# A change to a kernel

A Trainium2 kernel in raw Bass. Each change is traced through the code before it is run; then its result is given, and at the end why.

## The inputs

From the reference program:

~~~python
kernel_name = 'mk_adaln_ffn_d1_seqx_r2_9d275b'
~~~

The reference program's inputs, by name, type and shape:

~~~text
x: float32 [16, 512, 512]
fside_16xSxS_0: float32 [16, 512, 512]
cond_64: float32 [16, 64]
mask_BxS_bk0: bool [16, 512]
L0_cond_g_in: float32 [512]
L0_cond_null_attn_bias: float32 [16]
L0_cond_Wq: float32 [512, 1024]
L0_cond_Wkv: float32 [512, 128]
L0_cond_Wo: float32 [1024, 512]
L0_cond_g_out: float32 [512]
L0_ffn_norm_weight: float32 [512]
L0_ffn_router_weight: float32 [16, 512]
L0_ffn_router_bias: float32 [16]
L0_ffn_fc1_weight: float32 [16, 2048, 512]
L0_ffn_fc1_bias: float32 [16, 2048]
L0_ffn_fc2_weight: float32 [16, 512, 2048]
L0_ffn_fc2_bias: float32 [16, 512]
~~~

## The kernel

This version passes the check below. Parts that the changes do not touch are left out, as marked.

~~~python
from contextlib import ExitStack
import concourse.bass as bass
import concourse.mybir as mybir
from concourse.alu_op_type import AluOpType as ALU
F32 = mybir.dt.float32
F32R = mybir.dt.float32r
BF16 = mybir.dt.bfloat16
I32 = mybir.dt.int32
U32 = mybir.dt.uint32
U8 = mybir.dt.uint8
I16 = mybir.dt.int16
U16 = mybir.dt.uint16
ACT = mybir.ActivationFunctionType
AX_X = mybir.AxisListType.X
P = 128
B, S, D = 16, 512, 512
H, DH = 16, 64
E, F = 16, 2048
N = B * S
NT = N // P
QT = S // P
KD = D // P
# ... lines 23 to 33 left out
DEPTH = 7
# ... lines 35 to 46 stand in the diff
    "max_ready": 1, "max_kept": 1, "alpha_ready": 1, "probs_ready": 4, "pT_turned": 4, "pT_hi_done": 4,
    "pT_done": 4, "sum_kept": 1, "sum_ready": 1, "inv_ready": 1, "weight_ready": 1, "weight_turned": 1,
    "weight_copied": 1, "pv_ready": 2, "pv_scaled": 2, "old_scaled": 2, "o_ready": 2, "oT_hi_done": 2,
# ... lines 50 to 54 left out
    def __init__(self, eng, sem, base=0):
        self.eng, self.sem, self.base, self.n = eng, sem, base, 0
# ... lines 57 to 64 left out
def f32(ap):
    return ap.bitcast(F32)
def spread(ap, shape):
    return ap.unsqueeze(len(ap.shape)).to_broadcast(shape)
def alone(eng, passed):
    eng.sem_inc(passed, 1)
def make_lists(nc, ctx, io, keep):
    with ExitStack() as scope:
        def sb(name, shape, dt=F32):
            return scope.enter_context(nc.sbuf_tensor("lists_" + name, shape, dt))
        def sem(name):
            return ctx.enter_context(nc.semaphore("lists_" + name))
# ... lines 77 to 83 left out
        rank_k, pairs, key_tile, bias_tile, diag, query_tile, carry, junk = (
# ... lines 85 to 91 stand in the diff
            @block.sync
            def _(sp):
                sp.dma_start(mask8[:, :], io["mask"].to_broadcast([P, N])).then_inc(mask_in, 16)
                sp.dma_start(g_col[:, :], io["g_in"]).then_inc(gain_in, 16)
                sp.dma_start(keep["wkv_raw"], io["wkv"]).then_inc(raw_in[0], 16)
                for a in range(2):
                    sp.dma_start(keep["wq_raw"][a], io["wq"][:, a * KD // 2:(a + 1) * KD // 2, :]).then_inc(raw_in[1], 16)
                for group in keep["signals"].values():
                    for signal in group:
                        sp.sem_inc(signal, 1)
            @block.gpsimd
            def _(pool):
                ident = keep["ident"]
                pool.iota(slot[:, :], [[P, 2]], base=0, channel_multiplier=1,
                          allow_small_or_imprecise_dtypes=True).then_inc(slots_done, 1)
                pool.iota(query_tile, [[1, NT], [0, QT]], base=0, channel_multiplier=0,
                          allow_small_or_imprecise_dtypes=True).then_inc(iotas_done, 1)
                pool.iota(key_tile, [[QT, B], [0, QT], [1, QT]], base=0, channel_multiplier=0,
                          allow_small_or_imprecise_dtypes=True).then_inc(iotas_done, 1)
                pool.iota(bias_tile, [[0, B], [QT, QT], [1, QT]], base=0, channel_multiplier=0,
                          allow_small_or_imprecise_dtypes=True).then_inc(iotas_done, 1)
                pool.iota(diag, [[0, B], [1, QT], [-1, QT]], base=0, channel_multiplier=0,
                          allow_small_or_imprecise_dtypes=True).then_inc(iotas_done, 1)
                pool.memset(ident[:, :], 0.0).then_inc(ident_done, 1)
                pool.memset(keep["causal"][:, :, :], 0.0).then_inc(ident_done, 1)
                pool.memset(keep["half"][:, :], -0.5).then_inc(ident_done, 1)
                pool.wait_ge(ident_done, 3)
                pool.affine_select(out=ident[:, :], in_=ident[:, :], compare_op=ALU.not_equal, fill=1.0,
                                   base=0, pattern=[[-1, P]], channel_multiplier=1).then_inc(ident_done, 1)
# ... lines 121 to 144 stand in the diff
                step.inc(nc.vector.memset(zero[:, :], 0.0))
# ... lines 146 to 201 left out
def attend(nc, ctx, io, keep):
    with ExitStack() as scope:
        def sb(name, shape, dt=F32):
            return scope.enter_context(nc.sbuf_tensor("attend_" + name, shape, dt))
        signals = keep["signals"]
        cleared = [s for name in list(ATTEND_SIGNALS)[:CLEARED] for s in signals[name]]
        def sem(name):
            return signals[name][0]
        def sems(name, n):
            return signals[name]
# ... lines 212 to 218 stand in the diff
        kT_hi, kT_lo = sb("kT_hi", [P, 2, P], F32R), sb("kT_lo", [P, 2, P], F32R)
        v_hi, v_lo = sb("v_hi", [P, 3 * DH], F32R), sb("v_lo", [P, 3 * DH], F32R)
        q = sb("q", [P, H, DH])
# ... lines 222 to 235 left out
        oT_hi, oT_lo = sb("oT_hi", [P, KO, P], F32R), sb("oT_lo", [P, KO, P], F32R)
# ... lines 237 to 264 stand in the diff
            sems(n, 2) for n in ("q_ready", "q_kept", "q_turned", "qT_hi_done", "qT_done"))
        null_ready, null_summed, max_begun = sem("null_ready"), sem("null_summed"), sem("max_begun")
        hide_ready = sem("hide_ready")
        bias_ready, scored, biased, tile_max = (
            sems(n, 4) for n in ("bias_ready", "scored", "biased", "tile_max"))
# ... lines 270 to 273 left out
        sum_kept, sum_ready, inv_ready, weight_ready, weight_turned, weight_copied = (
# ... lines 275 to 284 left out
        lists_out, kl_in = sem("lists_out"), sem("kl_in")
# ... lines 286 to 291 stand in the diff
            if eng is nc.sync and isinstance(row, int) and row == 0 and column in (0, 4):
                return eng.value_load(keep["kl_i"][0:1, 0, column:column + 1], min_val=least, max_val=most)
            return eng.value_load(keep["kl"][0:1, bass.ds(row * KCOLS + column, 1)], min_val=least, max_val=most)
# ... lines 295 to 306 left out
        def is_last(edge, on, o):
            return edge and on(o) and not on(o + 1)
# ... lines 309 to 316 left out
        def done(eng, signal, n):
            eng.wait_ge(signal, n + 2)
        def free(eng, signal, n):
            eng.wait_ge(signal, n + 1)
        with nc.Block() as block:
            @block.sync
# ... lines 323 to 333 stand in the diff
                    free(sp, biased[c], n)
                    sp.dma_start(bias[:, c * GH:(c + 1) * GH, :],
                                 io["bias"][bass.ds(at * P, P), c * GH * P:(c + 1) * GH * P]
                                 .rearrange("p (h j) -> p h j", h=GH)).then_inc(bias_in[c], 16)
                def weights_out(n):
                    sp.wait_ge(weight_in, n * 32 + 1)
# ... lines 340 to 366 left out
                def store(n):
                    at = number(sp, n, 5, NT)
# ... lines 369 to 371 left out
                def load_constants():
# ... lines 373 to 377 left out
                    sp.dma_start(keep["router_wT"][:, :, :], io["router_wT"]).then_inc(keep["const_in"], 16)
                def share_list():
                    sp.wait_ge(keep["lists_done"], 1)
                    sp.dma_start(keep["kl_dram"].rearrange("(a p) c -> p a c", p=P), keep["kl_i"][:, :, :]).then_inc(lists_out, 16)
                    sp.wait_ge(lists_out, 17)
# ... lines 383 to 389 stand in the diff
                        load_query(j)
# ... lines 391 to 406 left out
                    if on(-2):
# ... lines 408 to 413 stand in the diff
            @block.gpsimd
            def _(pool):
                def root(n, variance, scale, out, ready, steps, signal):
                    done(pool, ready, n)
                    alone(pool, passed)
                    nc.gpsimd.tensor_scalar(out, variance, scale, EPS, ALU.mult, ALU.add).then_inc(steps, 1)
                    done(pool, steps, n)
                    nc.gpsimd.tensor_tensor(out, out, half[:, :], ALU.pow).then_inc(signal, 1)
                def shift(n, out, mean, r, ready, signal):
                    done(pool, ready, n)
# ... lines 424 to 436 stand in the diff
                    shift(n, o_b[:, :], o_mv[:, 0:1], o_r[:, :], o_root, o_scale)
# ... lines 438 to 507 left out
                def turn(j, on, upto, edge):
# ... lines 509 to 514 left out
                    if on(-7):
# ... lines 516 to 523 stand in the diff
                        add_new(j - 5, 1)
# ... lines 525 to 528 left out
                    if on(-2):
                        mask_tile(j - 2)
                    if on(-2):
# ... lines 532 to 541 stand in the diff
                        gain(j - 6)
                    if on(-3):
# ... lines 544 to 549 stand in the diff
            @block.scalar
            def _(act):
                def copy(n, out, source, ready, signal):
                    done(act, ready, n)
                    nc.scalar.activation(out, source, ACT.Copy).then_inc(signal, 1)
# ... lines 555 to 577 stand in the diff
                    done(act, k_turned, n)
                    nc.scalar.activation(kT_hi[0:DH, 0, :], b_kT[0:DH, 0:P], ACT.Copy)
                    nc.scalar.activation(kT_hi[DH:P, 1, :], b_kT[DH:P, 0:P], ACT.Copy).then_inc(kT_hi_done, 1)
                def value_parts(n):
                    free(act, pv_ready[0], n)
                    free(act, pv_ready[1], n)
                    copy(n, v_hi[:, DH:2 * DH], kkv[:, 2 * DH:3 * DH], kv_kept, v_hi_done)
# ... lines 585 to 591 stand in the diff
                    copy(n, flat(qT_hi[:, 4 * a:4 * a + 4, :]), b_qT[a][:, :], q_turned[a], qT_hi_done[a])
# ... lines 593 to 618 left out
                    nc.scalar.activation(y_sq[:, :], y, ACT.Square, accum_out=y_ms[:, :]).then_inc(y_squared, 1)
# ... lines 620 to 634 stand in the diff
                def turn(j, on, upto, edge):
# ... lines 636 to 659 left out
                    if on(-3) and not is_last(edge, on, -3):
# ... lines 661 to 676 stand in the diff
# ... lines 677 to 695 left out
            def _(dve):
                def rest(n, out, source, hi, ready, signal):
                    done(dve, ready, n)
                    nc.vector.tensor_tensor(out, source, f32(hi), ALU.subtract).then_inc(signal, 1)
                def stats(n, source, st, mv, steps, signal):
# ... lines 701 to 703 left out
# ... lines 704 to 723 stand in the diff
                    nc.vector.tensor_tensor(kT_lo[DH:P, 1, :], b_kT[DH:P, 0:P], f32(kT_hi[DH:P, 1, :]), ALU.subtract)\
# ... lines 725 to 807 left out
                def other_places():
                    step = Count(dve, keep["setup_step"], keep["steps"])
# ... lines 810 to 824 stand in the diff
                                            ALU.subtract).then_inc(wo_done, 1)
# ... lines 826 to 834 left out
                def turn(j, on, upto, edge):
                    if edge and on(0) and 0 < j < 3:
# ... lines 837 to 844 stand in the diff
# ... lines 845 to 849 left out
                    if is_last(edge, on, -5):
                        logits_elsewhere(j - 8)
                        at = number(dve, j - 7, 5, NT)
# ... lines 853 to 860 left out
                    if on(-4):
                        scale_new(j - 4, 1, is_last(edge, on, -4))
                    if is_last(edge, on, -4):
# ... lines 864 to 872 stand in the diff
# ... lines 873 to 897 left out
# ... lines 898 to 907 stand in the diff
# ... lines 908 to 915 left out
                    if on(-7) and not is_last(edge, on, -5):
                        at = number(dve, j - 7, 5, NT)
# ... lines 918 to 923 left out
            def _(pe):
                def turned(n, out, source, parts, ready, signal):
                    done(pe, ready, n)
# ... lines 927 to 939 stand in the diff
                                       (keep["wkv_hi"][:, k, :], keep["wkv_lo"][:, k, :]), k == 0, k == KD - 1)
                    last.then_inc(kv_ready, 1)
                def keys_turned(n):
# ... lines 943 to 949 stand in the diff
                        last = matmul3(nc, b_q[a][:, :], (qx_hi[:, k, :], qx_lo[:, k, :]),
                                       (keep["wq_hi"][:, k, cols], keep["wq_lo"][:, k, cols]), k == 0, k == KD - 1)
                    last.then_inc(q_ready[a], 1)
# ... lines 953 to 998 left out
# ... lines 999 to 1005 stand in the diff
                            pe.wait_ge(biased[0], upto(-3))
                            pe.wait_ge(biased[1], upto(-3))
                            pe.wait_ge(kv_kept, upto(-2))
                        pe.wait_ge(kT_done, upto(-2))
                        scores(j - 2, 0)
# ... lines 1011 to 1017 stand in the diff
# ... lines 1018 to 1028 left out
                    if on(-2):
                        if edge:
                            pe.wait_ge(biased[1], upto(-3))
                            pe.wait_ge(kv_kept, upto(-2))
# ... lines 1033 to 1047 stand in the diff
                            pe.wait_ge(pv_scaled[1], upto(-4))
                        pe.wait_ge(q_kept[0], upto(-1))
                        queries_turned(j - 1, 0)
# ... lines 1051 to 1059 stand in the diff
                    if on(-7):
# ... lines 1061 to 1076 left out
                    if on(-3):
                        if edge:
                            pe.wait_ge(pv_scaled[1], upto(-4))
                            pe.wait_ge(q_kept[0], upto(-1))
                        pe.wait_ge(qT_done[0], upto(-1))
                        products(j - 3, 1)
                    if on(0):
# ... lines 1084 to 1091 stand in the diff
                            pe.wait_ge(xnT_copied, upto(-7))
                            pe.wait_ge(pT_done[0], upto(-3))
                        pe.wait_ge(biased[2], upto(-2))
# ... lines 1095 to 1097 left out
                    if on(-2):
                        if edge:
# ... lines 1100 to 1110 stand in the diff
                        pe.wait_ge(logits_kept, upto(-7))
                        probs_turned(j - 2, 2)
                    if is_last(edge, on, -2):
                        pe.wait_ge(biased[0], upto(-2))
                        pe.wait_ge(biased[1], upto(-2))
# ... lines 1116 to 1134 left out
                    if on(0):
                        if edge:
                            pe.wait_ge(q_kept[0], upto(-1))
# ... lines 1138 to 1140 left out
                    if on(-2):
# ... lines 1142 to 1148 stand in the diff
                        project(j - 4, bank[0], range(5, KO))
                turns(pe, turn)
        with nc.Block() as block:
            @block.sync
            def _(sp):
                for s in cleared[0::5]:
                    sp.sem_clear(s)
            @block.gpsimd
            def _(pool):
                for s in cleared[1::5]:
                    pool.sem_clear(s)
            @block.scalar
            def _(act):
                for s in cleared[2::5]:
                    act.sem_clear(s)
            @block.vector
            def _(dve):
                for s in cleared[3::5]:
                    dve.sem_clear(s)
            @block.tensor
            def _(pe):
                for s in cleared[4::5]:
                    pe.sem_clear(s)
def route_and_experts(nc, ctx, io, keep):
    HALF = CAP // 2
# ... lines 1174 to 1189 left out
    with ExitStack() as scope:
        scope.enter_context(nc.allow_low_precision(reason="counts are whole numbers up to 1024"))
        def sb(name, shape, dt=F32):
            return scope.enter_context(nc.sbuf_tensor("experts_" + name, shape, dt))
        def sem(name):
            return ctx.enter_context(nc.semaphore("experts_" + name))
# ... lines 1196 to 1249 left out
        rank_g, low, greater, rest, equal = lg, val, val, mirror, key
# ... lines 1251 to 1272 left out
        same_i, same, before = p1_copy[:, 0:P].bitcast(I32), p1_copy[:, P:2 * P], p5_copy[:, 0:P]
# ... lines 1274 to 1810 left out
                def shift(a):
                    soft.wait()
                    t = tiles(a, 4)
                    nc.vector.tensor_tensor(gate[:, t, :], rows_lg[:, t, :], spread(row_max[:, t], [P, NT // 4, E]),
                                            ALU.subtract).then_inc(shifted, 1)
# ... lines 1816 to 1873 left out
                step.inc(nc.vector.tensor_copy(ident_r[:, :], keep["ident"][:, :]))
# ... lines 1875 to 2117 left out
                def keep_going(times, out):
                    for _ in range(times):
                        nc.tensor.matmul(out[:, 0:3 * P], same_r, whole, start=True, stop=True)
# ... lines 2121 to 2181 left out
                        last = nc.tensor.transpose(target[:, at:at + P], rows[:, c, k * P:(k + 1) * P], keep["ident"][:, :])
# ... lines 2183 to 2234 left out
def program(nc, io):
    ctx = ExitStack()
    with ctx:
        def sb(name, shape, dt=F32):
            return ctx.enter_context(nc.sbuf_tensor(name, shape, dt))
        keep = {
            "ident": sb("ident", [P, P]),
            "logits": sb("logits", [P, NT + 1, E]),
            "unseen": sb("unseen_tiles", [P, NT]),
            "xn_filled": ctx.enter_context(nc.semaphore("xn_filled")),
            "xn_dram": nc.dram_tensor("xn_dram", [(NT + 1) * P, D], F32).ap(),
            "meta_dram": nc.dram_tensor("meta_dram", [N, E], F32).ap(),
            "weight_dram": nc.dram_tensor("weight_dram", [4 * KO, P], F32).ap(),
            "kl_dram": nc.dram_tensor("kl_dram", [NPAIR, KCOLS], I32).ap(),
        }
        with ExitStack() as scope:
            def sa(name, shape, dt=F32):
                return scope.enter_context(nc.sbuf_tensor(name, shape, dt))
            keep |= {
# ... lines 2254 to 2267 left out
                "rows": sa("rows_y_xn", [P, 2, D]),
# ... lines 2269 to 2274 stand in the diff
                "raw_in": [scope.enter_context(nc.semaphore(n)) for n in ("wkv_in", "wq_in")],
            }
            weights = keep["rows"][:, :, :].rearrange("p a d -> p (a d)")
# ... lines 2278 to 2283 stand in the diff
            keep["signals"] = {}
            for at, (name, n) in enumerate(ATTEND_SIGNALS.items()):
                holder = scope if at < CLEARED else ctx
                keep["signals"][name] = [holder.enter_context(nc.semaphore(f"attend_{name}{k}")) for k in range(n)]
# ... lines 2288 to 2290 left out
def kernel(x, fside_16xSxS_0, cond_64, mask_BxS_bk0, L0_cond_g_in, L0_cond_null_attn_bias, L0_cond_Wq,
# ... lines 2292 to 2297 left out
    wkv = a(L0_cond_Wkv)
    wk, wv = wkv[:, :DH], wkv[:, DH:]
    cond = a(cond_64)
    w1 = a(L0_ffn_fc1_weight).reshape(E, FT // 2, 2, P, 2, 2, P).transpose(0, 1, 6, 2, 4, 5, 3)
    w1 = w1.reshape(E * FT // 2, P, 4, 2 * P)[:, :, [2, 0, 1, 3], :]
# ... lines 2303 to 2308 stand in the diff
        "wkv": np.concatenate([wk, wk, wv], 1).reshape(KD, P, 3 * DH).transpose(1, 0, 2),
        "wo": a(L0_cond_Wo).reshape(H, DH, D).reshape(KO, P, D).transpose(1, 0, 2),
# ... lines 2311 to 2324 left out
    io = {name: nc.dram_tensor("in_" + name, v.shape, mybir.dt.from_np(v.dtype), kind="ExternalInput").ap()
          for name, v in arrays.items()}
    io["out"] = nc.dram_tensor("out", (N, D), F32, kind="ExternalOutput").ap()
# ... lines 2328 to 2330 left out
~~~

## The check

Each version is built for the chip and then run in the instruction-level simulator with its race detector on. The run must end, and the outputs must be finite and agree with the reference within bounds. A version can fail by a data race, a semaphore race, a deadlock, NaN or inf, wrong values, a read of memory that it has not written, or a refusal by the build. The simulator fills memory that was never written with NaN and refuses most reads of bytes that still belong to an earlier tile. The race detector takes semaphore waits and drains, with what follows from them, as order. Queue order serves between TensorE's matmuls and transposes, except in the row-tile case below; on another engine it does not order a compute instruction's write after an earlier compute instruction's read, whatever the distance. It also counts as data races, when nothing orders them, two engines on one PSUM bank and 32-partition quadrant, reads included; two matmuls from different row tiles of one tiling mode into one bank and quadrant; and two Pool instructions in which different Q7 cores both read or both write the same 16 partitions, the cores being counted from each operand's start partition. A wait on an engine's compute instruction covers its earlier compute instructions. Most reads of SBUF or PSUM bytes last written under another tensor's name are refused, padding included.

## Change 1, to the kernel above

~~~diff
--- before.py
+++ after.py
@@ -35,12 +35,12 @@
 PIECES = 16
 NPAIR = 256
 EP = E + 2
-CLEARED = 54
+CLEARED = 50
 ATTEND_SIGNALS = {
-    "k_in": 1, "q_in": 1, "xn_out": 1, "bias_in": 4, "weight_out": 1, "weight_in": 1, "k_half": 1, "k_stats": 1,
-    "k_rooted": 1, "k_root": 1, "k_scale": 1, "k_normed": 1, "q_half": 1, "q_stats": 1, "q_rooted": 1, "q_root": 1,
-    "q_scale": 1, "q_normed": 1, "o_half": 1, "o_stats": 1, "o_rooted": 1, "o_root": 1, "o_scale": 1,
-    "y_normed": 1, "kx_turned": 1, "kx_hi_done": 1, "kx_done": 1, "qx_turned": 1, "qx_hi_done": 1, "qx_done": 1,
+    "k_in": 1, "kt_in": 1, "q_in": 1, "qt_in": 1, "xn_out": 1, "bias_in": 4, "weight_out": 1, "weight_in": 1, "k_half": 1,
+    "k_stats": 1, "k_rooted": 1, "k_root": 1, "q_half": 1, "q_stats": 1, "q_rooted": 1, "q_root": 1,
+    "o_half": 1, "o_stats": 1, "o_rooted": 1, "o_root": 1, "o_scale": 1,
+    "y_normed": 1, "kx_hi_done": 1, "kx_done": 1, "qx_hi_done": 1, "qx_done": 1,
     "kv_ready": 1, "kv_kept": 1, "k_turned": 1, "kT_hi_done": 1, "kT_done": 1, "v_hi_done": 1, "v_done": 1,
     "q_ready": 2, "q_kept": 2, "q_turned": 2, "qT_hi_done": 2, "qT_done": 2, "null_ready": 1, "null_summed": 1,
     "max_begun": 1, "hide_ready": 1, "bias_ready": 4, "scored": 4, "biased": 4, "tile_max": 4, "max_found": 1,
@@ -85,7 +85,8 @@
             keep[n] for n in ("rank_k", "pairs", "key_tile", "bias_tile", "off_diag", "query_tile", "carry", "junk"))
         seen_pair = pairs.rearrange("p (t k) -> p t k", k=QT)
         g_col, raw_in = keep["g_col"], keep["raw_in"]
-        mask_in, gain_in = sem("mask_in"), sem("gain_in")
+        mean_by = sb("mean_by", [P, KD, P])
+        mask_in, gain_in, mean_by_done = sem("mask_in"), sem("gain_in"), sem("mean_by_done")
         iotas_done, slots_done, ident_done = sem("iotas_done"), sem("slots_done"), sem("ident_done")
         hidden_done = sem("hidden_done")
         with nc.Block() as block:
@@ -121,24 +122,37 @@
                 pool.affine_select(out=keep["causal"][:, 1, :], in_=keep["causal"][:, 1, :],
                                    compare_op=ALU.is_ge, fill=MASKED, base=0, pattern=[[-1, P]],
                                    channel_multiplier=1).then_inc(ident_done, 1)
+                pool.memset(mean_by[:, :, :], 1.0 / D).then_inc(mean_by_done, 1)
+                pool.wait_ge(mean_by_done, 1)
+                pool.wait_ge(gain_in, 16)
+                nc.gpsimd.tensor_tensor(mean_by[:, :, :], mean_by[:, :, :], spread(g_col[:, :], [P, KD, P]), ALU.mult)\
+                    .then_inc(mean_by_done, 1)
                 pool.memset(keep["logits"][:, :, :], 0.0).then_inc(ident_done, 1)
                 pool.wait_ge(ident_done, 6)
+                pool.wait_ge(mean_by_done, 2)
+            @block.tensor
+            def _(pe):
+                pe.wait_ge(ident_done, 4)
+                for _ in range(40):
+                    nc.tensor.transpose(keep["banks"][1][:, 0:P], keep["ident"][:, :], keep["ident"][:, :])
+                pe.wait_ge(mean_by_done, 2)
+                pe.wait_ge(raw_in[1], 32)
+                for a in (1, 0):
+                    for k in range(KD):
+                        last = nc.tensor.matmul(keep["mean_q"][a], mean_by[:, k, :], keep["wq_raw"][k // 2][:, k % 2, a * 512:(a + 1) * 512],
+                                                start=k == 0, stop=k == KD - 1)
+                    last.then_inc(keep["mean_done"], 1)
+                pe.wait_ge(raw_in[0], 16)
+                for k in range(KD):
+                    last = nc.tensor.matmul(keep["mean_kv"], mean_by[:, k, :], keep["wkv_raw"][:, k, :], start=k == 0, stop=k == KD - 1)
+                last.then_inc(keep["mean_done"], 1)
+                pe.wait_ge(keep["mean_done"], 3)
             @block.scalar
             def _(act):
                 act.wait_ge(mask_in, 16)
                 nc.scalar.activation(keep["hidden"][:, 0:NT, :], mask8[:, :].rearrange("p (t j) -> p t j", j=P),
                                      ACT.Copy, bias=MASKED, scale=-MASKED).then_inc(hidden_done, 1)
-                act.wait_ge(gain_in, 16)
-                act.wait_ge(raw_in[0], 16)
-                for k in range(KD):
-                    nc.scalar.activation(keep["wkv_hi"][:, k, :], keep["wkv_raw"][:, k, :], ACT.Copy, scale=g_col[:, k:k + 1])\
-                        .then_inc(keep["hi_done"], 1)
-                act.wait_ge(raw_in[1], 32)
-                for k in range(KD // 2):
-                    nc.scalar.activation(keep["wq_hi"][:, k, :], keep["wq_raw"][0][:, k, :], ACT.Copy, scale=g_col[:, k:k + 1])\
-                        .then_inc(keep["hi_done"], 1)
                 act.wait_ge(hidden_done, 1)
-                act.wait_ge(keep["hi_done"], KD + KD // 2)
             @block.vector
             def _(dve):
                 step = Count(dve, keep["setup_step"])
@@ -212,7 +226,7 @@
         def flat(ap):
             return ap.rearrange("p a b -> p (a b)")
         k_x, q_x = sb("k_x", [P, D]), sb("q_x", [P, D])
-        k_n, q_n = sb("k_n", [P, D]), sb("q_n", [P, D])
+        k_t, q_t = sb("k_t", [P, KD, P]), sb("q_t", [P, KD, P])
         kx_hi, kx_lo = sb("kx_hi", [P, KD, P], F32R), sb("kx_lo", [P, KD, P], F32R)
         qx_hi, qx_lo = sb("qx_hi", [P, KD, P], F32R), sb("qx_lo", [P, KD, P], F32R)
         kkv = sb("kkv", [P, 3 * DH])
@@ -237,28 +251,25 @@
         y, xn = keep["rows"][:, 0, :], keep["rows"][:, 1, :]
         y_sq = sb("y_sq", [P, D], BF16)
         xnT = sb("xnT", [P, KD, P])
-        k_st, k_mv, k_r, k_b = sb("k_st", [P, 6]), sb("k_mv", [P, 2]), sb("k_r", [P, 1]), sb("k_b", [P, 1])
-        q_st, q_mv, q_r, q_b = sb("q_st", [P, 6]), sb("q_mv", [P, 2]), sb("q_r", [P, 1]), sb("q_b", [P, 1])
+        k_st, k_mv, k_r = sb("k_st", [P, 6]), sb("k_mv", [P, 2]), sb("k_r", [P, 1])
+        q_st, q_mv, q_r = sb("q_st", [P, 6]), sb("q_mv", [P, 2]), sb("q_r", [P, 1])
         o_st, o_mv, o_r, o_b = sb("o_st", [P, 6]), sb("o_mv", [P, 2]), sb("o_r", [P, 1]), sb("o_b", [P, 1])
         y_ms, y_r = sb("y_ms", [P, 1]), sb("y_r", [P, 1])
-        bank = [scope.enter_context(nc.psum_tensor(f"attend_bank{n}", [P, 512], F32)) for n in range(8)]
-        b_qx, b_kx, b_kv, b_kT = bank[5], bank[4], bank[0], bank[0]
+        bank = keep["banks"]
+        b_kv, b_kT = bank[0], bank[0]
         b_q, b_qT = (bank[6], bank[5]), (bank[6], bank[3])
         b_s = bank[0], bank[0], bank[7], bank[5]
         b_pT = bank[7], bank[2], bank[1], bank[3]
         b_pv = bank[2], bank[6]
         b_o, b_w, b_xnT, b_lg = bank[4], bank[5], bank[7], bank[1]
-        k_in, q_in, xn_out = sem("k_in"), sem("q_in"), sem("xn_out")
+        k_in, kt_in, q_in, qt_in, xn_out = sem("k_in"), sem("kt_in"), sem("q_in"), sem("qt_in"), sem("xn_out")
         bias_in = sems("bias_in", 4)
         weight_out, weight_in = sem("weight_out"), sem("weight_in")
-        k_half, k_stats, k_rooted, k_root, k_scale, k_normed = (
-            sem(n) for n in ("k_half", "k_stats", "k_rooted", "k_root", "k_scale", "k_normed"))
-        q_half, q_stats, q_rooted, q_root, q_scale, q_normed = (
-            sem(n) for n in ("q_half", "q_stats", "q_rooted", "q_root", "q_scale", "q_normed"))
+        k_half, k_stats, k_rooted, k_root = (sem(n) for n in ("k_half", "k_stats", "k_rooted", "k_root"))
+        q_half, q_stats, q_rooted, q_root = (sem(n) for n in ("q_half", "q_stats", "q_rooted", "q_root"))
         o_half, o_stats, o_rooted, o_root, o_scale, y_normed = (
             sem(n) for n in ("o_half", "o_stats", "o_rooted", "o_root", "o_scale", "y_normed"))
-        kx_turned, kx_hi_done, kx_done = sem("kx_turned"), sem("kx_hi_done"), sem("kx_done")
-        qx_turned, qx_hi_done, qx_done = sem("qx_turned"), sem("qx_hi_done"), sem("qx_done")
+        kx_hi_done, kx_done, qx_hi_done, qx_done = sem("kx_hi_done"), sem("kx_done"), sem("qx_hi_done"), sem("qx_done")
         kv_ready, kv_kept, k_turned, kT_hi_done, kT_done, v_hi_done, v_done = (
             sem(n) for n in ("kv_ready", "kv_kept", "k_turned", "kT_hi_done", "kT_done", "v_hi_done", "v_done"))
         q_ready, q_kept, q_turned, qT_hi_done, qT_done = (
@@ -286,6 +297,8 @@
         CONSTANTS = 9
         ident, half = keep["ident"], keep["half"]
         wo_raw = spread_w[:, :, :, :].rearrange("p w g q -> p (w g q)").rearrange("p (k d) -> p k d", d=D)
+        def half_wq(a):
+            return slice(a * 512, (a + 1) * 512)
         def half_wo(a):
             return slice(a * KO // 2, (a + 1) * KO // 2)
         def number(eng, row, column, most, least=0):
@@ -323,11 +336,17 @@
             def _(sp):
                 def load_key(n):
                     at = number(sp, n, 0, NT - 1)
-                    free(sp, k_normed, n)
+                    free(sp, k_half, n)
                     sp.dma_start(k_x[:, :], io["x"][bass.ds(at * P, P), :]).then_inc(k_in, 16)
+                def load_key_rows(n):
+                    at = number(sp, n, 0, NT - 1)
+                    free(sp, kx_done, n)
+                    sp.dma_start(k_t[:, :, :].rearrange("p k t -> p (k t)"), io["xT"][bass.ds(at * P, P), :]).then_inc(kt_in, 16)
                 def load_query(n):
                     at = number(sp, n, 4, NT - 1)
-                    free(sp, q_normed, n)
+                    free(sp, qx_done, n)
+                    sp.dma_start(q_t[:, :, :].rearrange("p k t -> p (k t)"), io["xT"][bass.ds(at * P, P), :]).then_inc(qt_in, 16)
+                    free(sp, q_half, n)
                     sp.dma_start(q_x[:, :], io["x"][bass.ds(at * P, P), :]).then_inc(q_in, 16)
                 def load_bias(n, c):
                     at = number(sp, n, 2, QT * QT - 1)
@@ -383,7 +402,7 @@
                     sp.dma_start(keep["kl"][:, :], keep["kl_dram"].rearrange("(o p) c -> o (p c)", o=1)).then_inc(kl_in, 16)
                 def turn(j, on, upto, edge):
                     if edge and on(0) and j == 2:
-                        sp.wait_ge(keep["lo_done"], 2 * KD)
+                        sp.wait_ge(keep["lo_done"], 2 * KD + 1)
                     if on(-2):
                         load_bias(j - 2, 0)
                     if on(0):
@@ -408,6 +427,8 @@
                         load_bias(j - 2, 1)
                     if on(-3):
                         weights_out(j - 3)
+                    if on(0):
+                        load_key_rows(j)
                 turns(sp, turn)
                 sp.wait_ge(xn_out, (full_turns(sp) + DEPTH) * 16 + 1)
                 alone(sp, passed)
@@ -424,13 +445,12 @@
                     alone(pool, passed)
                     nc.gpsimd.tensor_scalar(out, mean, r, -1.0, ALU.mult, ALU.mult).then_inc(signal, 1)
                 def key_root(n):
-                    free(pool, k_normed, n)
+                    free(pool, kv_kept, n)
                     root(n, k_mv[:, 1:2], 1.0, k_r[:, :], k_stats, k_rooted, k_root)
-                    shift(n, k_b[:, :], k_mv[:, 0:1], k_r[:, :], k_root, k_scale)
                 def query_root(n):
-                    free(pool, q_normed, n)
+                    free(pool, q_kept[0], n)
+                    free(pool, q_kept[1], n)
                     root(n, q_mv[:, 1:2], 1.0, q_r[:, :], q_stats, q_rooted, q_root)
-                    shift(n, q_b[:, :], q_mv[:, 0:1], q_r[:, :], q_root, q_scale)
                 def out_root(n):
                     free(pool, y_normed, n)
                     root(n, o_mv[:, 1:2], 1.0, o_r[:, :], o_stats, o_rooted, o_root)
@@ -516,8 +536,6 @@
                         rms_root(j - 7)
                     if on(-5) and not is_last(edge, on, -5):
                         add_new(j - 5, 0)
-                    if on(-1):
-                        key_root(j - 1)
                     if on(-3):
                         done(pool, max_kept, j - 3)
                     if on(-5) and not is_last(edge, on, -5):
@@ -532,10 +550,10 @@
                         mask_bias(j - 2, 0)
                     if on(-6):
                         out_root(j - 6)
+                    if on(-1):
+                        key_root(j - 1)
                     if on(-3):
                         carry = number(pool, j - 3, 6, 1)
-                    if on(0):
-                        query_root(j)
                     if on(-3):
                         new_sums(j - 3, carry)
                     if on(-6) and not is_last(edge, on, -6):
@@ -544,6 +562,8 @@
                         new_weight(j - 3)
                     if on(-4) and not is_last(edge, on, -4):
                         scale_old(j - 4, 0)
+                    if on(0):
+                        query_root(j)
                     if on(-2):
                         mask_bias(j - 2, 3)
                 turns(pool, turn)
@@ -555,23 +575,21 @@
                 def normed(n, out, source, r, b, ready, signal):
                     done(act, ready, n)
                     nc.scalar.activation(out, source, ACT.Identity, bias=b, scale=r).then_inc(signal, 1)
-                def key_norm(n):
-                    free(act, kx_turned, n)
-                    normed(n, k_n[:, :], k_x[:, :], k_r[:, :], k_b[:, :], k_scale, k_normed)
-                def query_norm(n):
-                    free(act, qx_turned, n)
-                    normed(n, q_n[:, :], q_x[:, :], q_r[:, :], q_b[:, :], q_scale, q_normed)
                 def key_rows(n):
                     free(act, kv_ready, n)
-                    copy(n, flat(kx_hi[:, :, :]), b_kx[:, :], kx_turned, kx_hi_done)
+                    act.wait_ge(kt_in, n * 16 + 17)
+                    nc.scalar.activation(flat(kx_hi[:, :, :]), flat(k_t[:, :, :]), ACT.Copy).then_inc(kx_hi_done, 1)
                 def query_rows(n):
                     free(act, q_ready[0], n)
                     free(act, q_ready[1], n)
-                    copy(n, flat(qx_hi[:, :, :]), b_qx[:, :], qx_turned, qx_hi_done)
+                    act.wait_ge(qt_in, n * 16 + 17)
+                    nc.scalar.activation(flat(qx_hi[:, :, :]), flat(q_t[:, :, :]), ACT.Copy).then_inc(qx_hi_done, 1)
                 def keep_keys(n):
                     free(act, k_turned, n)
                     free(act, v_done, n)
-                    copy(n, kkv[:, :], b_kv[:, 0:3 * DH], kv_ready, kv_kept)
+                    done(act, k_root, n)
+                    done(act, kv_ready, n)
+                    nc.scalar.activation(kkv[:, :], b_kv[:, 0:3 * DH], ACT.Copy, scale=k_r[:, :]).then_inc(kv_kept, 1)
                 def key_parts(n):
                     for c in range(NG):
                         free(act, scored[c], n)
@@ -585,7 +603,9 @@
                 def keep_queries(n, a):
                     free(act, null_ready, n)
                     free(act, q_turned[a], n)
-                    copy(n, flat(q[:, 8 * a:8 * a + 8, :]), b_q[a][:, :], q_ready[a], q_kept[a])
+                    done(act, q_root, n)
+                    done(act, q_ready[a], n)
+                    nc.scalar.activation(flat(q[:, 8 * a:8 * a + 8, :]), b_q[a][:, :], ACT.Copy, scale=q_r[:, :]).then_inc(q_kept[a], 1)
                 def query_parts(n, a):
                     free(act, scored[2 * a], n)
                     free(act, scored[2 * a + 1], n)
@@ -620,15 +640,19 @@
                 def xn_rows(n):
                     free(act, logit_ready, n)
                     copy(n, flat(xnT[:, :, :]), b_xnT[:, :], xn_turned, xnT_copied)
-                def split_wq(k):
-                    nc.scalar.activation(keep["wq_hi"][:, k, :], keep["wq_raw"][1][:, k - KD // 2, :], ACT.Copy,
-                                         scale=keep["g_col"][:, k:k + 1]).then_inc(keep["hi_done"], 1)
+                def split_wq(a, k):
+                    act.wait_ge(keep["centred"], (1 - a) * KD + k + 1)
+                    nc.scalar.activation(keep["wq_hi"][:, k, half_wq(a)], keep["wq_raw"][k // 2][:, k % 2, half_wq(a)], ACT.Copy)\
+                        .then_inc(keep["hi_done"], 1)
+                def split_wkv():
+                    act.wait_ge(keep["centred"], 3 * KD)
+                    nc.scalar.activation(flat(keep["wkv_hi"][:, :, :]), flat(keep["wkv_raw"]), ACT.Copy).then_inc(keep["hi_done"], 1)
                 filled = (0, 4, 8, 12, PIECES, PIECES, PIECES, PIECES)
                 def fill_pieces(first, last):
                     for piece in range(first, last):
                         fill(nc.scalar, keep, piece)
-                for k in range(KD // 2, KD):
-                    split_wq(k)
+                for k in range(KD):
+                    split_wq(1, k)
                 def split_wo(a):
                     act.wait_ge(wo_in, a * 16 + 17)
                     nc.scalar.activation(keep["wo_hi"][:, half_wo(a), :], wo_raw, ACT.Copy).then_inc(wo_hi_done, 1)
@@ -661,16 +685,17 @@
                         weights(j - 3)
                     if on(-3):
                         probs_part(j - 3, 1)
-                    if on(0):
-                        query_norm(j)
                     if on(-1):
                         keep_queries(j - 1, 0)
                     if on(-1):
                         query_parts(j - 1, 1)
                     if on(0):
                         query_rows(j)
-                    if on(0):
-                        key_norm(j)
+                        if edge and j == 0:
+                            for k in range(KD):
+                                split_wq(0, k)
+                            split_wkv()
+                            act.wait_ge(keep["hi_done"], 2 * KD + 1)
                         if edge:
                             fill_pieces(filled[j], filled[j + 1])
                     if on(-1):
@@ -704,20 +729,20 @@
                     nc.vector.bn_aggr(mv[:, :], st[:, :]).then_inc(signal, 1)
                 def key_stats(n):
                     dve.wait_ge(k_in, n * 16 + 17)
-                    free(dve, k_scale, n)
+                    free(dve, k_rooted, n)
                     stats(n, k_x[:, :], k_st, k_mv, k_half, k_stats)
                 def query_stats(n):
                     dve.wait_ge(q_in, n * 16 + 17)
-                    free(dve, q_scale, n)
+                    free(dve, q_rooted, n)
                     stats(n, q_x[:, :], q_st, q_mv, q_half, q_stats)
                 def out_stats(n, source):
                     done(dve, proj_ready, n)
                     free(dve, o_scale, n)
                     stats(n, source[:, :], o_st, o_mv, o_half, o_stats)
                 def key_rows(n):
-                    rest(n, flat(kx_lo[:, :, :]), b_kx[:, :], flat(kx_hi[:, :, :]), kx_hi_done, kx_done)
+                    rest(n, flat(kx_lo[:, :, :]), flat(k_t[:, :, :]), flat(kx_hi[:, :, :]), kx_hi_done, kx_done)
                 def query_rows(n):
-                    rest(n, flat(qx_lo[:, :, :]), b_qx[:, :], flat(qx_hi[:, :, :]), qx_hi_done, qx_done)
+                    rest(n, flat(qx_lo[:, :, :]), flat(q_t[:, :, :]), flat(qx_hi[:, :, :]), qx_hi_done, qx_done)
                 def key_parts(n):
                     done(dve, kT_hi_done, n)
                     nc.vector.tensor_tensor(kT_lo[0:DH, 0, :], b_kT[0:DH, 0:P], f32(kT_hi[0:DH, 0, :]), ALU.subtract)
@@ -810,15 +835,26 @@
                     hit_k = sc_list
                     name_pairs(nc, step, keep, 1, keep["hit"][:, 0:1], hit_k)
                     nc.vector.tensor_copy(keep["kl_i"][:, 1, :], keep["kl_f"][:, 1, :]).then_inc(keep["lists_done"], 1)
-                def split_first(name, k):
-                    raw = keep["wkv_raw"][:, k, :] if name == "wkv" else keep["wq_raw"][k // (KD // 2)][:, k % (KD // 2), :]
-                    dve.wait_ge(keep["hi_done"], (0 if name == "wkv" else KD) + k + 1)
-                    nc.vector.scalar_tensor_tensor(keep[name + "_lo"][:, k, :], raw, keep["g_col"][:, k:k + 1],
-                                                   f32(keep[name + "_hi"][:, k, :]), ALU.mult, ALU.subtract)\
-                        .then_inc(keep["lo_done"], 1)
+                def centre(raw, k, mean):
+                    nc.vector.scalar_tensor_tensor(raw, raw, keep["g_col"][:, k:k + 1], mean, ALU.mult, ALU.subtract)\
+                        .then_inc(keep["centred"], 1)
+                def centre_wq(a):
+                    for k in range(KD):
+                        centre(keep["wq_raw"][k // 2][:, k % 2, half_wq(a)], k, keep["mean_q"][a])
+                def split_wq(a):
+                    for k in range(KD):
+                        dve.wait_ge(keep["hi_done"], (1 - a) * KD + k + 1)
+                        nc.vector.tensor_tensor(keep["wq_lo"][:, k, half_wq(a)], keep["wq_raw"][k // 2][:, k % 2, half_wq(a)],
+                                                f32(keep["wq_hi"][:, k, half_wq(a)]), ALU.subtract).then_inc(keep["lo_done"], 1)
+                def split_wkv():
+                    dve.wait_ge(keep["hi_done"], 2 * KD + 1)
+                    nc.vector.tensor_tensor(flat(keep["wkv_lo"][:, :, :]), flat(keep["wkv_raw"]), f32(flat(keep["wkv_hi"][:, :, :])),
+                                            ALU.subtract).then_inc(keep["lo_done"], 1)
                 sc_list = flat(q_null[:, :, :])[:, 0:NT * QT]
                 other_places()
-                split_first("wq", 0)
+                dve.wait_ge(keep["mean_done"], 3)
+                centre_wq(1)
+                split_wq(1)
                 def split_wo(a):
                     dve.wait_ge(wo_hi_done, a + 2)
                     nc.vector.tensor_tensor(keep["wo_lo"][:, half_wo(a), :], wo_raw, f32(keep["wo_hi"][:, half_wo(a), :]),
@@ -837,8 +873,15 @@
                         split_wo(j - 1)
                     if on(-2):
                         begin_max(j - 2)
+                    if edge and on(0) and j == 0:
+                        query_rows(j)
+                        centre_wq(0)
+                        for k in range(KD):
+                            centre(keep["wkv_raw"][:, k, :], k, keep["mean_kv"])
                     if on(0):
                         query_stats(j)
+                        if edge and j == 0:
+                            split_wq(0)
                     if is_last(edge, on, -4):
                         carry = number(dve, j - 4, 6, 1)
                     if on(-2):
@@ -864,9 +907,6 @@
                         last_rows(j - 4, 1, carry)
                     if on(0):
                         key_stats(j)
-                        if edge and j == 0:
-                            for k in range(1, KD):
-                                split_first("wq", k)
                     if on(-2):
                         key_parts(j - 2)
                     if on(-3):
@@ -898,10 +938,10 @@
                     if on(-3):
                         probs_part(j - 3, 1)
                     if on(0):
-                        query_rows(j)
                         if edge and j == 0:
-                            for k in range(KD):
-                                split_first("wkv", k)
+                            split_wkv()
+                        else:
+                            query_rows(j)
                         if edge and j == 1:
                             dve.wait_ge(keep["const_in"], 6 * 16)
                             nc.vector.tensor_scalar(keep["null_bias"][:, :], keep["null_bias"][:, :], -1.0, None, ALU.mult)\
@@ -927,13 +967,9 @@
                     for k in range(parts):
                         last = nc.tensor.transpose(out[:, k * P:(k + 1) * P], source(k), ident[:, :])
                     last.then_inc(signal, 1)
-                def key_rows(n):
-                    turned(n, b_kx, lambda k: k_n[:, k * P:(k + 1) * P], KD, k_normed, kx_turned)
-                def query_rows(n):
-                    turned(n, b_qx, lambda k: q_n[:, k * P:(k + 1) * P], KD, q_normed, qx_turned)
                 def keys_values(n):
                     if isinstance(n, int) and n == 0:
-                        pe.wait_ge(keep["lo_done"], 2 * KD)
+                        pe.wait_ge(keep["lo_done"], 2 * KD + 1)
                     done(pe, kx_done, n)
                     for k in range(KD):
                         last = matmul3(nc, b_kv[:, 0:3 * DH], (kx_hi[:, k, :], kx_lo[:, k, :]),
@@ -943,7 +979,7 @@
                     turned(n, b_kT, lambda k: kkv[:, 0:P], 1, kv_kept, k_turned)
                 def queries(n, a):
                     if isinstance(n, int) and n == 0:
-                        pe.wait_ge(keep["lo_done"], KD)
+                        pe.wait_ge(keep["lo_done"], (2 - a) * KD)
                     done(pe, qx_done, n)
                     cols = slice(a * 512, (a + 1) * 512)
                     for k in range(KD):
@@ -999,7 +1035,7 @@
                 def keep_going(times, out):
                     for _ in range(times):
                         nc.tensor.transpose(out[:, 0:P], ident[:, :], ident[:, :])
-                keep_going(55, bank[1])
+                keep_going(60, bank[1])
                 def turn(j, on, upto, edge):
                     if on(-2):
                         if edge:
@@ -1011,7 +1047,6 @@
                     if on(-2):
                         if edge:
                             pe.wait_ge(biased[3], upto(-3))
-                            pe.wait_ge(qx_done, upto(-1))
                             pe.wait_ge(q_kept[1], upto(-1))
                         pe.wait_ge(weight_copied, upto(-3))
                         scores(j - 2, 3)
@@ -1033,15 +1068,6 @@
                             pe.wait_ge(kT_done, upto(-2))
                         pe.wait_ge(biased[0], upto(-2))
                         scores(j - 2, 1)
-                    if on(0):
-                        if edge:
-                            pe.wait_ge(qx_done, upto(-1))
-                            pe.wait_ge(q_kept[1], upto(-1))
-                            pe.wait_ge(weight_copied, upto(-3))
-                        pe.wait_ge(biased[3], upto(-2))
-                        query_rows(j)
-                        if edge and j == 0:
-                            keep_going(8, bank[1])
                     if on(-1):
                         if edge:
                             pe.wait_ge(qT_done[0], upto(-2))
@@ -1051,9 +1077,8 @@
                     if is_last(edge, on, -5):
                         keep_going(13, bank[0])
                     if on(-5) and not is_last(edge, on, -3):
-                        if edge and not is_last(edge, on, -5):
+                        if not is_last(edge, on, -5):
                             pe.wait_ge(y_normed, upto(-7) if is_last(edge, on, -4) else upto(-6))
-                        pe.wait_ge(kx_done, upto(-1))
                         project(j - 5, out_bank(edge, on, -5))
                     if is_last(edge, on, -6):
                         keep_going(27, bank[0])
@@ -1084,8 +1109,7 @@
                         if edge:
                             pe.wait_ge(q_kept[1], upto(-1))
                             pe.wait_ge(weight_copied, upto(-3))
-                            pe.wait_ge(biased[3], upto(-2))
-                        pe.wait_ge(qx_done, upto(0))
+                        pe.wait_ge(biased[3], upto(-2))
                         queries(j, 1)
                     if on(-6):
                         if edge:
@@ -1100,11 +1124,6 @@
                             pe.wait_ge(pT_done[3], upto(-3))
                         pe.wait_ge(qT_done[1], upto(-1))
                         probs_turned(j - 2, 3)
-                    if on(0):
-                        if edge:
-                            pe.wait_ge(kx_done, upto(-1))
-                        pe.wait_ge(y_normed, upto(-5))
-                        key_rows(j)
                     if on(-2):
                         if edge:
                             pe.wait_ge(pT_done[2], upto(-3))
@@ -1142,7 +1161,6 @@
                         if edge:
                             pe.wait_ge(weight_copied, upto(-3))
                             pe.wait_ge(biased[3], upto(-2))
-                            pe.wait_ge(qx_done, upto(0))
                         pe.wait_ge(q_kept[1], upto(0))
                         weights_turned(j - 2)
                     if is_last(edge, on, -2):
@@ -2269,6 +2287,9 @@
                 "hi_done": scope.enter_context(nc.semaphore("hi_done")),
                 "lo_done": scope.enter_context(nc.semaphore("lo_done")),
                 "lists_done": scope.enter_context(nc.semaphore("lists_done")),
+                "mean_done": scope.enter_context(nc.semaphore("mean_done")),
+                "centred": scope.enter_context(nc.semaphore("centred")),
+                "banks": [scope.enter_context(nc.psum_tensor(f"attend_bank{n}", [P, 512], F32)) for n in range(8)],
                 "const_in": scope.enter_context(nc.semaphore("const_in")),
                 "consts_ready": scope.enter_context(nc.semaphore("consts_ready")),
                 "setup_step": scope.enter_context(nc.semaphore("setup_step")),
@@ -2278,6 +2299,8 @@
             keep["wkv_raw"] = weights[:, 0:KD * 3 * DH].rearrange("p (k n) -> p k n", k=KD)
             keep["wq_raw"] = [keep[name][:, :, :].rearrange("p h j -> p (h j)").rearrange("p (k n) -> p k n", k=KD // 2)
                               for name in ("bias", "sc")]
+            keep["mean_q"] = [keep["banks"][3][:, :], keep["banks"][2][:, :]]
+            keep["mean_kv"] = keep["banks"][4][:, 0:3 * DH]
             lists = keep["spread_w"][:, :, :, :].rearrange("p w g q -> p (w g q)").rearrange("p (n k) -> p n k", k=NT * QT)
             keep |= {name: lists[:, n, :] for n, name in enumerate(
                 ("rank_k", "pairs", "key_tile", "bias_tile", "off_diag", "query_tile", "carry", "junk"))}
@@ -2303,6 +2326,7 @@
     w2 = a(L0_ffn_fc2_weight).reshape(E, D, FT // 2, 2, P).transpose(0, 2, 4, 3, 1)
     arrays = {
         "x": a(x).reshape(N, D),
+        "xT": a(x).reshape(NT, P, KD, P).transpose(0, 3, 2, 1).reshape(N, D),
         "bias": a(fside_16xSxS_0).reshape(H, QT, P, QT, P).transpose(1, 3, 2, 0, 4).reshape(QT * QT * P, H * P),
         "mask": a(mask_BxS_bk0).reshape(1, N),
         "wq": a(L0_cond_Wq).reshape(KD, P, H * DH).transpose(1, 0, 2),
~~~

### Trace

1. Hunks in order.
- `CLEARED` 54→50; six signal names go, `kt_in` and `qt_in` arrive.
- Lists phase: new `mean_by` [P,4,128] and `mean_by_done`; Pool fills it; a new PE block makes column means in banks 2, 3, 4; ACT loses its weight splits.
- `k_n/q_n` become `k_t/q_t`; `k_b/q_b` go; `bank` now comes from `keep`.
- SP loads `xT` into `k_t`, `q_t`.
- Pool: `shift` goes from the key and query roots; both roots move later.
- ACT: rows are copied from `k_t/q_t`; `keep_keys` and `keep_queries` scale by `k_r`, `q_r`; weight splits follow `centred`.
- DVE: `centre`, new splits, `query_rows(0)` moved early.
- PE: x transposes removed, waits rearranged.
- `program` and `arrays`: `mean_done`, `centred`, `banks`, `mean_q`, `mean_kv`, `xT`.

2. Does `CLEARED = 50` still cut at the same name? Removed: `k_scale, k_normed, q_scale, q_normed, kx_turned, qx_turned`, six, all before the cut. Added: two, also before it. 54−6+2 = 50. Semaphores: −4 signals, +2 in scope, +1 in ctx, one fewer at the attend peak. The experts' own total is left out.

3. Is the algebra right? Layer norm then the weight is r·(x−m)·(gW) = r·x·(gW − colmean(gW)). `mean_by` = g/D. With `lhsT = mean_by[:, k, :]`, every output row is Σ g·W/D over four k, the column mean on all 128 partitions. `centre` computes raw·g − mean. `keep_queries` and `keep_keys` multiply by r per token, and tokens are the output partitions. `xT` row at·128+p, column k·128+t is x[at·128+t, k·128+p], matching `wq` as (KD,P,·) turned to p-first. Values agree.

4. Operand legality. `centre` has one PSUM input (`mean`) and one SBUF tensor, which fits the Trainium skill's PSUM page: at most one PSUM tensor input for VectorE. Its output is SBUF fp32. The mean matmuls have N=512 and 192 fp32, each inside one bank. ACT.Copy with a [P,1] scale appeared before in the removed splits. Pool touches only SBUF.

5. Lists-phase order. Is `ident_done` ≥ 4 the finished identity? The three memsets give 3, Pool waits 3, and the ident select is the fourth; later increments come from the same engine after it. `mean_by`: memset (1), wait 1, wait `gain_in` 16, multiply (2). PE waits 2, `raw_in[1]` 32 and `raw_in[0]` 16. DVE waits `mean_done` 3, which carries `g_col` and the raw DMAs through Pool and PE. PE itself waits 3 before the block ends, so freeing `mean_by` is covered.

6. Turn 0 by hand, weight chain. DVE `centre_wq(1)`: `centred` 1..4. ACT `split_wq(1,k)` waits k+1, giving `hi_done` 1..4. DVE `split_wq(1)` waits k+1, giving `lo_done` 1..4. DVE then runs `query_rows(0)`, needing `qx_hi_done` from ACT `query_rows(0)`, needing `qt_in` 17 from SP `load_query(0)`; none of these needs DVE. Then `centre_wq(0)` gives `centred` 5..8 and wkv 9..12. ACT waits KD+k+1 and 12: `hi_done` 5..8, 9. DVE waits 5..8 and 9: `lo_done` 8, then 9. PE `queries(0,1)` waits 4, `queries(0,0)` waits 8, `keys_values(0)` waits 9; SP waits 9. The counts close, with no cycle.
In-place `raw` rewritten by DVE, then read by DVE for lo: the `hi_done` wait carries ACT's `centred` wait, so write-before-read is ordered.

7. Mean banks against attend. Bank 2 is read by `centre_wq(1)`, bank 3 by `centre_wq(0)`, bank 4 by the wkv centring; all precede `split_wq(0)`, hence `lo_done` 8. PE uses bank 1 (`keep_going`) before turn 0, and banks 5, 6 in turn 0. `queries_turned(0,1)` into bank 3 is in turn 1 or later, after PE waited 8. Banks 2 and 4 get scores and projections later still. No collision.

8. New buffers in a middle trip, n. `load_key_rows` waits `kx_done` for n−1, after DVE read `k_t`, and that DVE read followed ACT's. `load_query` waits `qx_done` for `q_t` and `q_half` for `q_x`. `k_x` is now read only by stats, so `k_half` suffices. `k_mv` rewrite waits `k_rooted`, the variance's only reader; the mean is no longer read. `k_r` rewrite waits `kv_kept`, `q_r` waits both `q_kept`. `kx_hi/kx_lo` rewrites rest on `kv_ready`, through `kx_hi_done` for lo. Base 1 makes n·16+17 the right threshold: 17 for n=0.

9. Removed PE waits. `kx_done` before `project` guarded bank 4 as `b_kx`, which no longer exists. Bank 4 is now freed by y_normed alone: turn j−1's removed `key_rows` waited `upto(-5)`, item j−6. The replacement waits `upto(-6)` in turn j, the same item, and now outside edges too. `query_rows` had carried `biased[3]` for bank 5; `queries(j,1)` now waits `biased[3], upto(-2)` unconditionally, which also covers the next turn's `scores(j-2,3)`. `weights_turned` keeps `q_kept[1], upto(0)`, covering the ACT read of bank 5; the dropped `qx_done` concerned `b_qx` only.

10. Could the moved Pool roots deadlock? `query_root(j)` waits `q_kept` of j−1. ACT turn j performs `keep_queries(j-1,0)` before anything needing `q_root(j)`; that one needs `q_root(j-1)`, from the previous Pool turn. `mask_bias(j-2,3)` follows `query_root(j)`, and PE `queries(j,1)` waits on its result; but `query_root(j)` needs only `q_ready(j-1)`, from PE's previous turn. `key_root(j)` in Pool turn j+1 needs `kv_kept(j-1)`, hence `keys_values(j-1)`. PE's `weights_turned(j-2)` at the end of turn j seems to need Pool `new_weight(j-2)`, after that `key_root`. It closes if `keys_values(j-1)` comes earlier in PE turn j; that call is in left-out lines, so this stays a residual risk, not a finding.

11. Last trips. `is_last(-4)` keeps `upto(-7)` as before, and `on(0)` was already off in the turn before, so no lost wait mattered. `load_key_rows` follows `on(0)`, so its last DMA is consumed by ACT's wait on `kt_in`.

12. Weighing. No certain fault is printed. The riskiest new access is DVE's in-place `centre` on `wq_raw` with PSUM means, closed by `dve.wait_ge(keep["mean_done"], 3)` and the `hi_done` waits. The remaining doubt is a cycle through the moved Pool roots, then semaphore reuse in the experts. The forecast is a pass.

Verdict before the run: it passes the check (chance of passing: 76 in 100).

### Result

The version passed the check. It also gave the right result on a Trainium2 chip.

## Why change 1 passed

A near version deadlocked:

~~~text
DeadlockException: Deadlock detected!
simulate(): machine quiescent with 15 timeline(s) still parked — deadlock:
  Core 0: ACT waits for PL, PL waits for ACT.
  The program has branches, so an instruction said to be still to come may never run.
  Core 0: ACT is stuck at I-3641 (Activation, kernel.py:577): attend_o_scale0 (Sem134) is 1 and must be >= 2. PL I-2363 (TensorScalarPtr, kernel.py:446) would add 1, but comes 7 instructions after I-2351, where PL is stuck; 7 more instructions would add to it.
[cut]
~~~

From that version to this one:

~~~diff
--- before.py
+++ after.py
@@ -549,8 +549,8 @@
                     if on(-2):
                         mask_bias(j - 2, 0)
+                    if on(-6):
+                        out_root(j - 6)
                     if on(-1):
                         key_root(j - 1)
-                    if on(-6):
-                        out_root(j - 6)
                     if on(-3):
                         carry = number(pool, j - 3, 6, 1)
~~~

The order of Pool's roots could most easily have broken. In this version `out_root(j - 6)` comes before `key_root(j - 1)`.

The near version had them the other way round. There ACT is stuck at I-3641, the `normed` activation, with `attend_o_scale0` at 1 and needing 2. With `done` waiting for n + 2, that is item 0, so `out_root(0)` in turn 6. The `shift` at the end of `out_root` would add the 1 (I-2363), but Pool is stuck 7 instructions earlier at I-2351.

The message does not name Pool's wait. Likely it is `free(pool, kv_kept, n)` in `key_root(5)`, which needs `kv_kept` at 6: item 4, written by ACT's `keep_keys(4)`. That copy likely stands behind the stuck activation in ACT's queue; its place is left out. ACT then waits for Pool and Pool for ACT.

With `out_root` first, `o_scale` is given before Pool waits for `kv_kept`, so ACT goes on to `keep_keys`. The deciding rule comes from the code and the message: each engine meets its waits in queue order, so a signal that another engine needs first must not stand behind a wait on that engine's later work.

The weight folding also holds: `centred`, `hi_done` and `lo_done` reach 12, 9 and 9, as their waits ask.

The trace in hindsight. The deciding place is step 10, which asks whether the moved Pool roots can deadlock. It follows `query_root` and `key_root` but never sets `key_root` against `out_root` and `o_scale`, the order that deadlocked in the near version; it leaves a residual risk on left-out lines.

Step 6 has a false clause, "none of these needs DVE": on ACT's queue `split_wq(1, k)` stands before `query_rows(0)` and waits for `centred` up to 4. DVE has given those by then, so the conclusion stands. Step 7 errs in saying that bank 2 gets scores: `b_s` is banks 0, 0, 7 and 5, and bank 2 serves `b_pT[1]` and `b_pv[0]`; its conclusion does not rest on that. Step 10's "needs only `q_ready(j-1)`" leaves out `q_stats` of item j, which `query_root(j)` awaits from DVE.

The recounted sums hold: 54−6+2 = 50, and `lo_done` 4, 8, 9. The pass settles the doubts left in step 12, the root cycle and the experts' semaphores, for this version.

To carry over. When blocks with waits are moved within one engine's turn, list for each the signals it gives and the item its `free` waits for, and check that no signal another engine needs first stands behind a wait on that engine's later work.
